# A change to a kernel

A Trainium2 kernel in raw Bass for eight cores. Each change is traced through the code before it is run; then its result is given, and at the end why.

## The inputs

From the reference program:

~~~python
kernel_name = 'mk_seq_postln_d1_jaxref_1024_541b17'
~~~

The reference program's inputs, by name, type and shape, before any split over the cores:

~~~text
L0_attn_x: float32 [8, 2048, 1024]
L0_attn_ln1_g: float32 [1024]
L0_attn_ln1_b: float32 [1024]
L0_attn_Wk: float32 [1024, 1024]
L0_attn_Wv: float32 [1024, 1024]
L0_attn_Wr: float32 [1024, 1024]
L0_attn_Wo: float32 [1024, 1024]
L0_attn_time_decay: float32 [1024]
L0_attn_time_first: float32 [1024]
L0_attn_mix_k: float32 [1024]
L0_attn_mix_v: float32 [1024]
L0_attn_mix_r: float32 [1024]
L0_attn_ln2_g: float32 [1024]
L0_attn_ln2_b: float32 [1024]
L0_attn_Wfk: float32 [1024, 4096]
L0_attn_Wfv: float32 [4096, 1024]
L0_attn_Wfr: float32 [1024, 1024]
L0_ffn_W_experts: float32 [8, 1024, 1024]
L0_ffn_b_experts: float32 [8, 1024]
L0_ffn_W_router: float32 [8, 1024]
L0_ffn_b_router: float32 [8]
~~~

## The kernel

This version passes the check below. Parts that the changes do not touch are left out, as marked.

~~~python
import numpy as np
import concourse.bass as bass
import concourse.mybir as mybir
from concourse.bass_utils import run_bass_kernel_spmd
F32 = mybir.dt.float32
BF16 = mybir.dt.bfloat16
I32 = mybir.dt.int32
U32 = mybir.dt.uint32
ALU = mybir.AluOpType
ACT = mybir.ActivationFunctionType
AX = mybir.AxisListType
D = 1024
NT = 8
L = 2048
C = 512
NC = L // C
NG = L // 128
F = 4096
E = 8
LNEPS = 1e-5
WKVEPS = 1e-8
ACT_SET_LN_EXP = 6
HT = 22
NTILE = 2 * HT
GA = 12
NA = 6
ROWW = 1552
XBO = 1024
XBW = ROWW - XBO
XGR = 6
XTR = 3
YOR = 5
NW = 5 * NC
def build_nc():
    nc = bass.Bass("TRN2", target_bir_lowering=False)
    def din(name, shape):
        return nc.dram_tensor(name, shape, F32, kind="ExternalInput").ap()
    def dint(name, shape, dt):
        return nc.dram_tensor(name, shape, dt, kind="Internal").ap()
    x_h = din("x", [L, D])
    Wk_h = din("Wk", [D, D])
    Wv_h = din("Wv", [D, D])
    Wr_h = din("Wr", [D, D])
    Wo_h = din("Wo", [D, D])
    Wfk_h = din("Wfk", [D, F])
    Wfv_h = din("Wfv", [F, D])
    Wfr_h = din("Wfr", [D, D])
    WexpT_h = din("WexpT", [E, D, D])
    cols_h = din("cols", [128, 9 * NT])
    wrt_h = din("wrt", [128, NT * E])
    bexp_h = din("b_experts", [E, D])
    brouter_h = din("b_router", [1, E])
    out_h = nc.dram_tensor("out", [L, D], F32, kind="ExternalOutput").ap()
    x2_hbm = dint("x2_hbm", [L, D], F32)
    z2_hbm = dint("z2_hbm", [L, D], BF16)
    row_hbm = dint("row_hbm", [L, ROWW], F32)
    xb_hbm = dint("xb_hbm", [L, XBW], F32)
    y_hbm = dint("y_hbm", [L, D], F32)
    wfk_b = dint("wfk_b", [D, F], BF16)
    wfv_b = dint("wfv_b", [F, D], BF16)
    wfr_b = dint("wfr_b", [D, D], BF16)
    wexp_b = dint("wexp_b", [E, D, D], BF16)
    MB = 17536
    CAP = 211808
    A0 = 12288
    cur = [0]
    def size_of(shape, dtype):
        return int(np.prod(shape[1:])) * (2 if dtype == BF16 else 4)
    def const_at(name, shape, dtype):
        off = cur[0]
        cur[0] = (off + size_of(shape, dtype) + 31) & ~31
        assert cur[0] <= A0, (name, cur[0])
        return nc.alloc_sbuf_tensor_at(name, shape, dtype, offset=MB + off)
    def at(name, shape, dtype, off):
        assert A0 + off + size_of(shape, dtype) <= CAP, (name, off)
        return nc.alloc_sbuf_tensor_at(name, shape, dtype, offset=MB + A0 + off)
# ... lines 77 to 84 left out
    ident_f = const_at("ident_f", [128, 128], F32)
    ident_b = const_at("ident_b", [128, 128], BF16)
    tri_b = const_at("tri_b", [128, 128], BF16)
    ones_b = const_at("ones_b", [128, 128], BF16)
# ... lines 89 to 92 left out
    carB = const_at("carB", [128, NT], F32)
    st = [const_at(f"st{i}", [128, 12], F32) for i in range(2)]
    mv = [const_at(f"mv{i}", [128, 2], F32) for i in range(2)]
    ngm = [const_at(f"ngm{i}", [128, 1], F32) for i in range(2)]
    rs = [const_at(f"rs{i}", [128, 2], F32) for i in range(2)]
    st2 = [const_at(f"stb{i}", [128, 12], F32) for i in range(2)]
    mv2 = [const_at(f"mvb{i}", [128, 2], F32) for i in range(2)]
# ... lines 100 to 148 left out
    tok_f = const_at("tok_f", [128, HT], F32)
    tok_u = [const_at(f"tok_u{r}", [128, HT], U32) for r in range(2)]
    g1, b1, g2, b2, mk, mvv, mr, td, tf = [cols[:, i * NT:(i + 1) * NT] for i in range(9)]
    Wk_sb = at("Wk_sb", [128, NT * D], BF16, 0)
# ... lines 153 to 160 left out
    XP = C + 2
# ... lines 162 to 169 left out
    xw = [at(f"xw{i}", [128, D], F32, 186400 + 4096 * i) for i in range(2)]
    z2 = [at(f"z2{i}", [128, D], BF16, 194592 + 2048 * i) for i in range(2)]
    Wfv_s = [at(f"Wfv_s{h}", [128, 32 * C], BF16, 32768 * h) for h in range(2)]
    wring = [at("wr0", [128, NT * D], BF16, 65536), at("wr1", [128, NT * D], BF16, 90112)]
    ym = at("ym", [128, NT * C], BF16, 81920)
    z2in = at("z2in", [128, 4 * D], BF16, 106496)
    yn = at("yn", [128, NT * XP], BF16, 114688)
    rr = [at(f"rr{i}", [128, D], BF16, 122912 + 2048 * i) for i in range(4)]
    kk = [at(f"kk{j}", [128, C], BF16, 131104 + 1024 * j) for j in range(32)]
    RB4 = 4 * ROWW
    x3 = [at(f"x3_{i}", [128, ROWW], F32, 163872 + RB4 * i) for i in range(4)]
    x3b = [t.bitcast(BF16)[:, 2 * XBO + 32:2 * ROWW] for t in x3]
    t1 = [at(f"t1_{i}", [128, C], F32, 188704 + 2048 * i) for i in range(2)]
    rrt = t1 + [at("rrt2", [128, C], F32, 192800)]
    xh = t1
    x3T = at("x3T", [128, D], F32, 194848)
    Wxp = [at(f"Wxp{k}", [128, E * D], BF16, 16384 * k) for k in range(NT)]
    KORD = [4, 5, 6, 0, 1, 2, 3, 7]
    XGO = [131104 + RB4 * i for i in range(4)] + [163872, 163872 + RB4]
    xr_ = [at(f"xrow{i}", [128, ROWW], F32, o) for i, o in enumerate(XGO)]
    xg = [t.bitcast(BF16)[:, 2 * XBO + 32:2 * ROWW] for t in xr_]
    xgT = [at(f"xgT{i}", [128, D], BF16, 131104 + 4 * RB4 + 2048 * i) for i in range(XTR)]
    yo = [at(f"yo{i}", [128, D], F32, o) for i, o in enumerate((188704, 192800, 176288, 180384, 184480))]
    bank = [nc.alloc_psum_tensor(f"bank{i}", [128, 512], F32) for i in range(8)]
    Tb = [bank[i].bitcast(BF16) for i in range(2)]
    Tf = [bank[0], bank[1]]
    KB, VB, RB, WB = bank[2], bank[3], bank[4], [bank[6], bank[7]]
    KKB, RRB, FB = [bank[2], bank[3]], [bank[4], bank[5]], [bank[6], bank[7]]
    YB = [[bank[2 + 2 * i], bank[3 + 2 * i]] for i in range(3)]
    def yb(t):
        return YB[2 * (t % 2)] if t < NA else YB[(1, 0, 2)[(t - NA) % 3]]
    def sem(name):
        return nc.alloc_semaphore(name)
    col_ld, wrt_ld, br_ld, bexp_ld = sem("col_ld"), sem("wrt_ld"), sem("br_ld"), sem("bexp_ld")
    const, cdve, ewc = sem("const"), sem("cdve"), sem("ewc")
    wk_ld = [sem(f"wk_ld{h}") for h in range(2)]
    wv_ld = [sem(f"wv_ld{h}") for h in range(2)]
    wr_ld = [sem(f"wr_ld{h}") for h in range(2)]
    wo_ld = sem("wo_ld")
    wfk_ca = [sem(f"wfk_ca{q}") for q in range(4)]
    wfv_ca = [sem(f"wfv_ca{q}") for q in range(4)]
# ... lines 211 to 221 left out
    wev, bn2, z2s = sem("wev"), sem("bn2"), sem("z2s")
    ring_ld = [sem(f"ring_ld{i}") for i in range(2)]
    wfv_ld = [sem(f"wfv_ld{q}") for q in range(4)]
    z2in_ld = sem("z2in_ld")
    s_ld = [sem(f"s_ld{i}") for i in range(4)]
    xh_ld = [sem(f"xh_ld{i}") for i in range(2)]
    ynz, yms, xas = sem("ynz"), sem("yms"), sem("xas")
    kkmm, relu, sq = sem("kkmm"), sem("relu"), sem("sq")
    rrmm, rre, rrs = sem("rrmm"), sem("rre"), sem("rrs")
    ffmm, ffe, x3a, bn3, x3n, x3c = sem("ffmm"), sem("ffe"), sem("x3a"), sem("bn3"), sem("x3n"), sem("x3c")
    row_st = [sem(f"row_st{i}") for i in range(4)]
    lgm, negs, exs = sem("lgm"), sem("negs"), sem("exs")
    rwds, rwtm, rwts, biasm, biase = (
        sem("rwds"), sem("rwtm"), sem("rwts"), sem("biasm"), sem("biase"))
    cums, ohqs, mtm, mts = sem("cums"), sem("ohqs"), sem("mtm"), sem("mts")
    cntm, sels, selm, idxs = sem("cntm"), sem("sels"), sem("selm"), sem("idxs")
    wx_ld = [sem(f"wx_ld{k}") for k in range(NT)]
    xg_ld = [sem(f"xg_ld{i}") for i in range(XGR)]
    yg_ld = [sem(f"yg_ld{i}") for i in range(XGR)]
    xtp, xte, pmm, yev, bn4, lno = sem("xtp"), sem("xte"), sem("pmm"), sem("yev"), sem("bn4"), sem("lno")
    y_st = [sem(f"y_st{i}") for i in range(YOR)]
    o_st = [sem(f"o_st{i}") for i in range(YOR)]
    def rows_of(h, g):
        return h[g * 128:(g + 1) * 128, :]
    def xtile(g):
        return xr[g - 2] if g in (2, 3) else xl[g % 2]
    def xtile_ld(g):
        return (xl_ld[g], 16) if g < 4 else (xl_ld[g % 2], 16 * (g // 2))
    def xnc(d, o, w):
        return xn[:, d * XP + o: d * XP + o + w]
    def ync(d, o, w):
        return yn[:, d * XP + o: d * XP + o + w]
    def blk(t, d):
        return t[:, d * C:(d + 1) * C]
    def wq(t, kt, o, w):
        return t[:, kt * D + o: kt * D + o + w]
    def halves(t, h):
        return t[:, h * C:(h + 1) * C]
    def u_ff(c, d):
        if c == 0:
            return 32 + d
        return 24 + 16 * c + (d if d < 6 else d + 2)
    def u_rt(g, h):
        c, i = g // 4, g % 4
        if c == NC - 1:
            return 40 + 16 * c + 2 * i + h
        return 40 + 16 * c + (6 if i == 0 else 8 + 2 * i) + h
    FFORD = [[(k // 2, k % 2) for k in range(8)]] * (NC - 1) + [
        [(0, 0), (0, 1), (1, 0), (1, 1), (2, 0), (3, 0), (2, 1), (3, 1)]]
    def ff_k(c, k):
        i, h = FFORD[c][k]
        return 4 * c + i, h
    def stages(c, idx):
        if c == NC - 1:
            return [(idx - o, 4 * c + i) for i, o in enumerate((2, 4, 7, 8)) if 0 <= idx - o <= 5]
        out = []
        for i in range(3, -1, -1):
            pos = idx - 2 * i - 2
            if 0 <= pos <= 6 and pos != 3:
                out.append((pos if pos < 3 else pos - 1, 4 * c + i))
        return out
    def lg_bank(g):
        return FB[0] if g < 12 and g % 4 > 1 else KKB[0]
    def mt_bank(g):
        if g == NG - 1:
            return RRB[1], 256
        return FB[1] if g < 12 and g % 4 else KKB[1], 0
    def attn_t(c, d):
        lo = 2 if c == 0 else 0
        if c + 1 < NC and lo <= d < lo + 4:
            return [(c + 1, 2 * (d - lo)), (c + 1, 2 * (d - lo) + 1)]
        return []
    def attn_mix(c, d):
        if c + 1 == NC:
            return []
        if c == 0:
            return [[], [], [0], [1, 2], [3, 4], [5], [6], [7]][d]
        return [[0], [1], [2], [3], [4], [5], [6, 7], []][d]
# ... lines 300 to 303 left out
    def sq_src(h, off, w, n):
        return bass.AP(h.tensor, off, [[w, 128], [128 * w, NT], [1, n]])
    def sq_dst(t, o, n):
        return bass.AP(t, o, [[NT * D, 128], [D, NT], [1, n]])
    def load_xl(e, g):
        if g > 5:
            e.wait_ge(zs, g - 1)
        elif g > 3:
            e.wait_ge(zs, g - 3)
        e.dma_start(xtile(g)[:], rows_of(x_h, g)).then_inc(xtile_ld(g)[0], 16)
    def load_xr(e, g):
        if g > 1:
            e.wait_ge(wev, 2 * (g - 1))
        else:
            e.wait_ge(zs, 3 + g)
        e.dma_start(xr[g % 2][:], rows_of(x_h, g)).then_inc(xr_ld[g % 2], 16)
    def store_x2(e, g):
        e.wait_ge(wev, 2 * (g + 1))
        e.dma_start(rows_of(x2_hbm, g), xw[g % 2][:]).then_inc(x2_st[g % 2], 16)
    def store_z2(e, g):
        e.wait_ge(z2s, g + 1)
        e.dma_start(rows_of(z2_hbm, g), z2[g % 2][:]).then_inc(z2_st[g % 2], 16)
    def load_wfv(e, q, h):
        e.dma_start(bass.AP(Wfv_s[h], q * 8 * C, [[32 * C, 128], [C, 8], [1, C]]),
                    bass.AP(wfv_b.tensor, q * 8 * 128 * D + h * C, [[D, 128], [128 * D, 8], [1, C]])
                    ).then_inc(wfv_ld[q], 16)
# ... lines 330 to 376 left out
    def load_ring(e, w):
# ... lines 378 to 387 left out
        else:
            e.wait_ge(wfr_ca, 16)
            src = sq_src(wfr_b, 0, D, D)
        e.dma_start(sq_dst(wring[w % 2], 0, D), src).then_inc(ring_ld[w % 2], 16)
    def load_s(e, g):
        if g > 3:
            e.wait_ge(row_st[g % 4], 32 * (g // 4))
        e.wait_ge(x2_st[g % 2], 16 * (g // 2 + 1))
        e.dma_start(x3[g % 4][:, 0:D], rows_of(x2_hbm, g)).then_inc(s_ld[g % 4], 16)
    def load_xh(e, g):
        if g % 4 == 0 and g:
            e.wait_ge(x3a, 2 * g)
        for h in range(2):
            n = 2 * g + h
            if n > 1:
                e.wait_ge(xas, n - 1)
            e.dma_start(xh[h][:], x_h[g * 128:(g + 1) * 128, h * C:(h + 1) * C]).then_inc(xh_ld[h], 16)
    def store_row(e, g):
        e.wait_ge(biase, 2 * (g + 1))
        e.dma_start(rows_of(row_hbm, g), x3[g % 4][:]).then_inc(row_st[g % 4], 16)
        e.dma_start(rows_of(xb_hbm, g), x3[g % 4][:, XBO:ROWW]).then_inc(row_st[g % 4], 16)
    def load_z2in(e, c):
        e.wait_ge(tp, u_ff(c - 1, 7) + 1)
        for i in range(2):
            e.wait_ge(z2_st[i], 16 * 2 * (c + 1))
        e.dma_start(bass.AP(z2in, 0, [[4 * D, 128], [D, 4], [1, D]]),
                    bass.AP(z2_hbm.tensor, c * C * D, [[D, 128], [128 * D, 4], [1, D]])).then_inc(z2in_ld, 16)
# ... lines 415 to 440 left out
                load_plane(e, 7, 0, E // 2)
            if c + 1 < NC:
                store_row(e, 4 * c)
    def load_plane(e, k, lo, hi):
        e.dma_start(bass.AP(Wxp[k], lo * D, [[E * D, 128], [D, hi - lo], [1, D]]),
                    bass.AP(wexp_b.tensor, lo * D * D + k * 128 * D, [[D, 128], [D * D, hi - lo], [1, D]])
                    ).then_inc(wx_ld[k], 16)
    def moe_sync(e):
        e.wait_ge(ffmm, 30)
        for k in range(2):
            load_plane(e, k, 0, E)
        e.wait_ge(ffmm, 32)
        for k in range(2, 4):
            load_plane(e, k, 0, E)
        e.wait_ge(ffe, 32)
        load_plane(e, 7, E // 2, E)
        for g in range(12, 16):
            store_row(e, g)
        for i in range(YOR):
            e.wait_ge(o_st[i], 16 * sum(1 for t in range(HT, NTILE) if t % YOR == i))
    def pe_attn_t(e, c, d):
        n = 8 * c + d
        if d == 0:
            e.wait_ge(zs, 4 * (c + 1))
        if n > 1:
            e.wait_ge(te, n - 1)
        for i in range(4):
            m = e.transpose(Tb[n % 2][:, i * 128:(i + 1) * 128], z[i][:, d * 128:(d + 1) * 128], ident_b[:])
        m.then_inc(tp, 1)
    def pe_ff_t(e, c, d):
        n = u_ff(c, d)
        if d == 0:
            e.wait_ge(z2in_ld, 16 * (c + 1))
        e.wait_ge(te, n - 1)
        for i in range(4):
            m = e.transpose(Tb[n % 2][:, i * 128:(i + 1) * 128], z2in[:, i * D + d * 128: i * D + d * 128 + 128],
                            ident_b[:])
        m.then_inc(tp, 1)
    def pe_group(e, out, lhs, rhs, n, s, ready=None):
        for kt in range(n):
            if ready is not None:
                e.wait_ge(ready, kt + 1)
            m = e.matmul(out, lhs(kt), rhs(kt), start=(kt == 0), stop=(kt == n - 1))
        m.then_inc(s, 1)
    def pe_wo(e, c, d):
        n = 8 * c + d
        i, h = d // 2, d % 2
        if d == 0:
            e.wait_ge(ws, 8 * (c + 1))
            if c == 0:
                e.wait_ge(wo_ld, 16)
        if n > 1:
            e.wait_ge(wev, n - 1)
        pe_group(e, WB[h][:], lambda kt: wr_[c % 2][:, kt * C + i * 128: kt * C + i * 128 + 128],
                 lambda kt: wq(Wo_sb, kt, h * C, C), NT, womm)
    def pe_attention(e):
        for d in range(NT):
            pe_attn_t(e, 0, d)
        for c in range(NC):
            par = c % 2
            for d in range(NT):
# ... lines 502 to 506 left out
                if n:
                    e.wait_ge(eks, n)
                pe_group(e, KB[:], lambda kt: wq(Wk_sb, kt, d * 128, 128), lambda kt: blk(xm_k[par], kt), NT, kmm,
                         mixk if n == 0 else None)
                if c == 0 and d % 4 == 0:
                    e.wait_ge(wv_ld[d // 4], 16)
# ... lines 513 to 588 left out
    def pe_ff(e):
        for c in range(NC):
# ... lines 591 to 621 left out
            for k in range(8):
                n = 8 * c + k
                i, h = k // 2, k % 2
                if n > 1:
                    e.wait_ge(rre, n - 1)
                pe_group(e, RRB[h][:], lambda kt: ync(kt, 1 + i * 128, 128), lambda kt: wq(wring[w % 2], kt, h * C, C),
                         NT, rrmm)
            for k in range(8):
# ... lines 630 to 643 left out
                for s, g in stages(c, k):
                    pe_stage(e, s, g)
                if c == NC - 1 and k == 0:
                    pe_select_a(e)
    def pe_select_a(e):
        e.wait_ge(sels, 1)
        e.wait_ge(mts, GA)
        e.wait_ge(rre, 32)
        e.matmul(RRB[1][:, 48:48 + NA], mtab[:, 0:128], sel_a[:], start=True, stop=True)
        e.matmul(RRB[1][0:1, 56:56 + NA], ecol[:], sel_a[:], start=True, stop=True).then_inc(selm, 1)
    def pe_select_b(e):
        e.wait_ge(sels, 2)
        e.wait_ge(mts, NG)
        e.matmul(RRB[1][:, 64:64 + HT - NA], mtab[:, 0:128], sel_0[:], start=True, stop=True)
        e.matmul(RRB[1][:, 88:88 + HT], mtab[:, 128:256], sel_1[:], start=True, stop=True)
        e.matmul(RRB[1][0:1, 256:256 + HT - NA], ecol[:], sel_0[:], start=True, stop=True)
        e.matmul(RRB[1][0:1, 288:288 + HT], ecol[:], sel_1[:], start=True, stop=True).then_inc(selm, 1)
    def pe_xt(e, t):
        e.wait_ge(xg_ld[t % XGR], 16 * (t // XGR + 1))
        if t > 1:
            e.wait_ge(xte, t - 1)
        for kt in range(NT):
            m = e.transpose(Tb[t % 2][:, kt * 128:(kt + 1) * 128], xg[t % XGR][:, kt * 128:(kt + 1) * 128], ident_b[:])
        m.then_inc(xtp, 1)
    def pe_tile(e, t):
        e.wait_ge(xte, t + 1)
        if t == 0:
            e.wait_ge(negs, NG)
            e.wait_ge(mts, NG - 1)
        elif t == 1:
            e.wait_ge(ffe, 32)
        elif t < NA:
            e.wait_ge(yev, 2 * (t - 1))
        elif t == NA:
            e.wait_ge(biase, 2 * NG)
            e.wait_ge(idxs, 2)
        else:
            e.wait_ge(yev, 2 * (t - 2))
        with e.register() as slot_reg:
            e.reg_load(slot_reg, eoff_i[0:1, t:t + 1])
            start = e.snap(slot_reg, donate=True, min_val=0, max_val=(E - 1) * D)
            kept = []
            for i, kt in enumerate(KORD):
                if t == 0:
                    e.wait_ge(wx_ld[kt], 32 if kt == 7 else 16)
                for h in range(2):
                    m = e.matmul(yb(t)[h][:], xgT[t % XTR][:, kt * 128:(kt + 1) * 128],
                                 Wxp[kt][:, bass.ds(start + h * C, C)], start=(i == 0), stop=(i == NT - 1))
                    addr = int(m.ins.ins[0].regref.split("_")[-1])
                    e.free_register(bass.RegisterHandle("PE_tmp_%d" % addr, mybir.EngineType.PE))
                    if i == 0:
                        kept += [addr - 2] if h == 0 else [addr - 4, addr - 2]
            m.then_inc(pmm, 1)
            for r in kept:
                e.free_register(bass.RegisterHandle("PE_tmp_%d" % r, mybir.EngineType.PE))
    def pe_moe(e):
        for idx in range(8, 14):
            for s, g in stages(NC - 1, idx):
                pe_stage(e, s, g)
            if idx == 9:
# ... lines 704 to 706 left out
                pe_xt(e, 1)
            elif idx == 10:
                pe_tile(e, 0)
            elif idx == 11:
                pe_tile(e, 1)
                pe_select_b(e)
                pe_xt(e, 2)
        for t in range(2, NTILE):
            if t + 1 < NTILE:
                pe_xt(e, t + 1)
            pe_tile(e, t)
    def pe_prog(e):
        e.wait_ge(cdve, 1)
        pe_attention(e)
        e.wait_ge(cdve, 3)
        e.wait_ge(const, NCONST)
        pe_ff(e)
        pe_moe(e)
    def act_ln_small(e, mvt, rst, ngt):
        e.activation(rst[:, 0:1], mvt[:, 1:2], ACT.Ln, bias=lneps[:, 0:1])
        e.drain()
        e.activation(rst[:, 0:1], rst[:, 0:1], ACT.Exp, scale=-0.5)
        e.drain()
        e.activation(rst[:, 1:2], ngt[:, 0:1], ACT.Identity, scale=rst[:, 0:1])
        e.drain()
    def act_z(e, g):
        e.wait_ge(bn1, g + 1)
        act_ln_small(e, mv[g % 2], rs[g % 2], ngm[g % 2])
        if g % 4 == 0 and g:
            e.wait_ge(tp, 8 * (g // 4))
        e.activation(z[g % 4][:], xtile(g)[:], ACT.Identity, scale=rs[g % 2][:, 0:1],
                     bias=rs[g % 2][:, 1:2]).then_inc(zs, 1)
    def act_evac(e, c, d):
        n = 8 * c + d
        e.wait_ge(tp, n + 1)
        if c:
            e.wait_ge(mix, 8 * (c - 1) + d + 1)
            e.copy(xnc(d, 0, 1), xnc(d, C, 1))
            e.drain()
        e.activation(xnc(d, 1, C), Tb[n % 2][:, 0:C], ACT.Identity, scale=g1[:, d:d + 1],
                     bias=b1[:, d:d + 1]).then_inc(te, 1)
    def act_ff_evac(e, c, d):
        n = u_ff(c, d)
# ... lines 750 to 758 left out
        e.activation(ync(d, 1, C), Tb[n % 2][:, 0:C], ACT.Identity, scale=g2[:, d:d + 1],
                     bias=b2[:, d:d + 1]).then_inc(te, 1)
    def act_z2(e, g):
        e.wait_ge(bn2, g + 1)
        act_ln_small(e, mv2[g % 2], rs2[g % 2], ngm2[g % 2])
        if g > 1:
            e.wait_ge(z2_st[g % 2], 16 * (g // 2))
        e.activation(z2[g % 2][:], xw[g % 2][:], ACT.Identity, scale=rs2[g % 2][:, 0:1],
                     bias=rs2[g % 2][:, 1:2]).then_inc(z2s, 1)
    def act_ek(e, n):
        e.wait_ge(kmm, n + 1)
        if n > 1:
            e.wait_ge(scb, n - 1)
        e.activation(ek[n % 2][:], KB[:], ACT.Exp).then_inc(eks, 1)
    def act_lnb(e, n):
        e.wait_ge(scb, n + 1)
        e.copy(carB[:, n % NT: n % NT + 1], Bs[n % 2][:, C - 1:C]).then_inc(carb, 1)
        e.drain()
        e.activation(Bs[n % 2][:], Bs[n % 2][:], ACT.Ln, bias=wkveps[:, 0:1]).then_inc(lnb, 1)
    def act_q(e, n):
        e.wait_ge(rmm, n + 1)
        if n > 1:
            e.wait_ge(ws, n - 1)
        e.activation(qs[n % 2][:], RB[:], ACT.Exp, scale=-1.0).then_inc(qes, 1)
        e.drain()
        e.activation(qs[n % 2][:], qs[n % 2][:], ACT.Ln, bias=1.0).then_inc(l1s, 1)
    def act_rc(e, n):
        e.wait_ge(lsum, n + 1)
        e.activation(qs[n % 2][:], qs[n % 2][:], ACT.Exp, scale=-1.0).then_inc(rcs, 1)
    def act_attention(e):
        for d in range(NT):
# ... lines 790 to 813 left out
    def act_stage(e, s, g):
        if s == 0:
            if g:
                e.wait_ge(lgm, g)
            for h in range(2):
                u = u_rt(g, h)
                e.wait_ge(tp, u + 1)
                e.copy(x3T[:, h * C:(h + 1) * C], Tf[u % 2][:]).then_inc(te, 1)
        elif s == 1:
            e.wait_ge(negs, g + 1)
            e.activation(ex8[:], mx8[:], ACT.Exp, bias=negm[:, 0:1]).then_inc(exs, 1)
    def act_ln3(e, g):
        e.wait_ge(bn3, g + 1)
        act_ln_small(e, mv2[g % 2], rs2[g % 2], ngm2[g % 2])
        e.activation(x3[g % 4][:, 0:D], x3[g % 4][:, 0:D], ACT.Identity, scale=rs2[g % 2][:, 0:1],
                     bias=rs2[g % 2][:, 1:2]).then_inc(x3n, 1)
    def act_ff(e):
        for c in range(NC):
            for j in range(32):
                n = 32 * c + j
                e.wait_ge(kkmm, n + 1)
                if j == 0 and c:
                    e.wait_ge(ffmm, 8 * c)
                e.activation(kk[j][:], KKB[n % 2][:], ACT.Relu, scale=0.5).then_inc(relu, 1)
                if c and j % 4 == 3:
                    for s, g in stages(c - 1, 8 + j // 4):
                        act_stage(e, s, g)
            for s in range(8 + 2):
                e.drain()
                if s < 8:
# ... lines 844 to 846 left out
                    e.wait_ge(rrmm, n + 1)
                    e.activation(rrt[s % 3][:], RRB[s % 2][:], ACT.Exp, scale=-1.0).then_inc(rre, 1)
                if 1 <= s < 9:
                    e.activation(rrt[(s - 1) % 3][:], rrt[(s - 1) % 3][:], ACT.Ln, bias=1.0)
                if s >= 2:
                    k = s - 2
                    e.activation(halves(rr[k // 2], k % 2), rrt[k % 3][:], ACT.Exp, scale=-1.0).then_inc(rrs, 1)
            for k in range(8):
                if k < 4 and c + 1 < NC:
# ... lines 856 to 864 left out
    def act_moe(e):
        def evac(t):
            e.wait_ge(xtp, t + 1)
            if t >= XTR:
                e.wait_ge(pmm, t - XTR + 1)
            e.copy(xgT[t % XTR][:], Tb[t % 2][:]).then_inc(xte, 1)
        evac(0)
        for t in range(NTILE):
            if t + 1 < NTILE:
                evac(t + 1)
            if t > HT + 1:
                act_fin(e, t - 2)
        for t in range(NTILE - 2, NTILE):
            act_fin(e, t)
    def act_fin(e, t):
        k = t - HT
        e.wait_ge(bn4, k + 1)
        act_ln_small(e, mv[k % 2], rs[k % 2], ngm[k % 2])
        e.activation(yo[t % YOR][:], yo[t % YOR][:], ACT.Identity, scale=rs[k % 2][:, 0:1],
                     bias=rs[k % 2][:, 1:2]).then_inc(lno, 1)
    def act_prog(e):
        e.add_instruction(mybir.InstLoadActFuncSet(
            name=e.bass.get_next_instruction_name(), act_func_set_id=ACT_SET_LN_EXP, ins=[], outs=[]))
        e.wait_ge(const, 3)
        for g in range(4):
            act_z(e, g)
        e.wait_ge(const, NCONST)
        e.wait_ge(col_ld, 16)
        e.activation(tdtmp[:], td, ACT.Exp)
        e.drain()
        e.activation(ew_c[:], tdtmp[:], ACT.Exp, scale=-1.0).then_inc(ewc, 1)
        e.activation(etf_c[:], tf, ACT.Exp).then_inc(ewc, 1)
        act_attention(e)
        act_ff(e)
        act_moe(e)
    def dve_stats(e, src, stt, mvt, ngt, s):
        e.bn_stats(stt[:, 0:6], src[:, 0:C])
        e.bn_stats(stt[:, 6:12], src[:, C:D])
        e.drain()
        e.bn_aggr(mvt[:], stt[:])
        e.drain()
        e.tensor_scalar(ngt[:], mvt[:, 0:1], -1.0, None, ALU.mult).then_inc(s, 1)
    def dve_ln1(e, g):
        s, v = xtile_ld(g)
        e.wait_ge(s, v)
        if g > 1:
            e.wait_ge(zs, g - 1)
        dve_stats(e, xtile(g), st[g % 2], mv[g % 2], ngm[g % 2], bn1)
    def mix_one(e, dst, m, c, d, s):
        e.scalar_tensor_tensor(blk(dst[c % 2], d), blk(xm_r[c % 2], d), m[:, d:d + 1], xnc(d, 0, C),
                               ALU.mult, ALU.add).then_inc(s, 1)
    def dve_dx(e, c, d):
        e.wait_ge(te, 8 * c + d + 1)
        if c > 1 and d == 0:
            e.wait_ge(rmm, 8 * (c - 1))
        e.tensor_tensor(blk(xm_r[c % 2], d), xnc(d, 1, C), xnc(d, 0, C), ALU.subtract)
        e.drain()
    def dve_mix(e, c, d):
        dve_dx(e, c, d)
        mix_one(e, xm_k, mk, c, d, mixk)
        mix_one(e, xm_v, mvv, c, d, mixv)
        mix_one(e, xm_r, mr, c, d, mix)
    def dve_scan(e, n):
# ... lines 928 to 940 left out
        else:
            ia, ib = carA[:, d:d + 1], carB[:, d:d + 1]
            e.wait_ge(carb, 8 * (c - 1) + d + 1)
        e.tensor_tensor_scan(Bs[n % 2][:], ew_b, ek[n % 2][:], ib, ALU.mult, ALU.add).then_inc(scb, 1)
        e.tensor_tensor_scan(As[n % 2][:], ew_b, pp[n % 2][:], ia, ALU.mult, ALU.add)
    def dve_lsum(e, n):
        e.wait_ge(lnb, n + 1)
        e.wait_ge(l1s, n + 1)
        e.tensor_tensor(qs[n % 2][:], qs[n % 2][:], Bs[n % 2][:], ALU.add).then_inc(lsum, 1)
    def dve_w(e, n):
        c, d = n // NT, n % NT
        e.wait_ge(rcs, n + 1)
        if c > 1 and d == 0:
            e.wait_ge(womm, 8 * (c - 1))
        e.tensor_copy(carA[:, d:d + 1], As[n % 2][:, C - 1:C])
        e.tensor_tensor(blk(wr_[c % 2], d), As[n % 2][:], qs[n % 2][:], ALU.mult).then_inc(ws, 1)
    def dve_resid(e, c, d):
# ... lines 958 to 960 left out
        if h == 0:
            e.wait_ge(xr_ld[g % 2], 16 * (g // 2 + 1))
            if g > 1:
                e.wait_ge(z2s, g - 1)
                e.wait_ge(x2_st[g % 2], 16 * (g // 2))
        e.tensor_tensor(halves(xw[g % 2], h), WB[h][:], halves(xr[g % 2], h), ALU.add).then_inc(wev, 1)
        e.drain()
        e.bn_stats(st2[g % 2][:, 6 * h:6 * h + 6], halves(xw[g % 2], h))
        if h == 1:
            e.drain()
            e.bn_aggr(mv2[g % 2][:], st2[g % 2][:])
            e.drain()
            e.tensor_scalar(ngm2[g % 2][:], mv2[g % 2][:, 0:1], -1.0, None, ALU.mult).then_inc(bn2, 1)
    def dve_ym(e, c, d):
        n = u_ff(c, d)
        e.wait_ge(te, n + 1)
        if c and d == 0:
            e.wait_ge(kkmm, 32 * c)
        e.tensor_tensor(blk(ym, d), ync(d, 1, C), ync(d, 0, C), ALU.add).then_inc(yms, 1)
    def dve_attention(e):
        for d in range(NT):
# ... lines 982 to 1006 left out
    def dve_stage(e, s, g):
        if s == 1:
# ... lines 1009 to 1016 left out
            e.drain()
            e.tensor_scalar(negm[:], mx8[:, 0:1], -1.0, None, ALU.mult).then_inc(negs, 1)
            e.max_index(ix8[:], mx8[:], lg[:])
            e.drain()
# ... lines 1021 to 1038 left out
            e.drain()
            e.scalar_tensor_tensor(rwd[:], o12[:, 0:8], pw[:, 0:1], rwd[:], ALU.mult, ALU.add).then_inc(rwds, 1)
        elif s == 2:
            oht = oh[g % 2]
# ... lines 1043 to 1046 left out
            e.tensor_copy(rwT_b[g % 3][:], RRB[1][0:8, 128:256]).then_inc(rwts, 1)
            e.tensor_tensor(cum[:], cum[:], oht[:], ALU.add).then_inc(cums, 1)
            e.drain()
            e.tensor_reduce(rank[:], bass.AP(t16, 0, [[16, 128], [8, 2], [1, 8]]), AX.X, ALU.add)
# ... lines 1051 to 1073 left out
        elif s == 3:
# ... lines 1075 to 1079 left out
            bk, o = mt_bank(g)
            e.tensor_tensor(mtab[:], bk[:, o:o + 256], mtab[:], ALU.add).then_inc(mts, 1)
        elif s > 3:
            h = s - 4
            e.wait_ge(biasm, 2 * g + h + 1)
            e.wait_ge(x3c, g + 1)
            e.tensor_tensor(halves(x3[g % 4], h), RRB[0][:, 0:C], halves(x3[g % 4], h), ALU.add).then_inc(biase, 1)
    def by_expert(t, o, n):
        return bass.AP(t, o, [[t.shape[1], 128], [8, n], [1, 8]])
    def eq_by(n):
        return bass.AP(eqm, 0, [[8, 128], [0, n], [1, 8]])
    def dve_index_a(e):
# ... lines 1092 to 1115 left out
        e.drain()
        e.tensor_scalar(sel_a[:], iota_f[:, 0:NA], pos2[:, 0:1], None, ALU.is_equal).then_inc(sels, 1)
    def dve_index_b(e):
        e.drain()
# ... lines 1120 to 1146 left out
        e.tensor_scalar(sel_0[:], iota_f[:, 0:HT - NA], pos2[:, 0:1], None, ALU.is_equal)
        e.tensor_scalar(sel_1[:], iota_f[:, 0:HT], pos2[:, 1:2], None, ALU.is_equal).then_inc(sels, 1)
    def dve_tok(e, r, lo, hi, o):
        e.tensor_scalar(tok_f[:, 0:hi - lo], RRB[1][:, o:o + hi - lo], -1.0, 4096.0, ALU.mult, ALU.add)
        e.drain()
        return e.tensor_copy(tok_u[r][:, lo:hi], tok_f[:, 0:hi - lo])
    def dve_lists_a(e):
        e.wait_ge(selm, 1)
        e.tensor_copy(eoff_i[0:1, 0:NA], RRB[1][0:1, 56:56 + NA])
        dve_tok(e, 0, 0, NA, 48).then_inc(idxs, 1)
    def dve_lists_b(e):
        e.wait_ge(selm, 2)
        e.tensor_copy(eoff_i[0:1, NA:HT], RRB[1][0:1, 256:256 + HT - NA])
        e.tensor_copy(eoff_i[0:1, HT:2 * HT], RRB[1][0:1, 288:288 + HT])
        dve_tok(e, 0, NA, HT, 64)
        e.drain()
        dve_tok(e, 1, 0, HT, 88).then_inc(idxs, 1)
    def dve_ff(e):
        for c in range(NC):
# ... lines 1166 to 1171 left out
            for k in range(8):
# ... lines 1173 to 1177 left out
                if n > 1:
                    e.wait_ge(x3a, n - 1)
                e.tensor_tensor(t1[n % 2][:], FB[n % 2][:], halves(rr[g % 4], h), ALU.mult).then_inc(ffe, 1)
                e.wait_ge(x3a, n + 1)
                e.bn_stats(st2[g % 2][:, 6 * h:6 * h + 6], halves(x3[g % 4], h))
                if h == 1:
                    if g > 1:
                        e.wait_ge(x3n, g - 1)
                    e.drain()
                    e.bn_aggr(mv2[g % 2][:], st2[g % 2][:])
                    e.drain()
                    e.tensor_scalar(ngm2[g % 2][:], mv2[g % 2][:, 0:1], -1.0, None, ALU.mult).then_inc(bn3, 1)
                if c + 1 < NC and k < 4:
                    for d in range(2 * k, 2 * k + 2):
                        dve_ym(e, c + 1, d)
                for s, g in stages(c, k):
                    dve_stage(e, s, g)
                if c == NC - 1 and k == 0:
                    dve_lists_a(e)
    def dve_out(e, t):
        r, k = (0, t) if t < HT else (1, t - HT)
        for h in range(2):
            if h == 0:
                e.wait_ge(pmm, t + 1)
                if t >= HT:
                    e.wait_ge(yg_ld[t % XGR], 16 * sum(1 for q in range(HT, t + 1) if q % XGR == t % XGR))
                if t == 2:
                    e.wait_ge(row_st[2], 32 * 4)
                elif t == 3:
                    e.wait_ge(row_st[3], 32 * 4)
                if t >= YOR:
                    p = t - YOR
                    if p < HT:
                        e.wait_ge(y_st[t % YOR], 16 * (p // YOR + 1))
                    else:
                        e.wait_ge(o_st[t % YOR], 16 * sum(1 for q in range(HT, p + 1) if q % YOR == t % YOR))
            e.scalar_tensor_tensor(halves(yo[t % YOR], h), yb(t)[h][:], xr_[t % XGR][:, D + r:D + r + 1],
                                   halves(xr_[t % XGR], h), ALU.mult, ALU.add).then_inc(yev, 1)
        if r:
            if k > 1:
                e.wait_ge(lno, k - 1)
            e.drain()
            dve_stats(e, yo[t % YOR], st[k % 2], mv[k % 2], ngm[k % 2], bn4)
    def dve_moe(e):
        for idx in range(8, 14):
            for s, g in stages(NC - 1, idx):
                dve_stage(e, s, g)
            if idx == 11:
                dve_out(e, 0)
                dve_lists_b(e)
        for t in range(1, NTILE):
            dve_out(e, t)
    def dve_prog(e):
        e.wait_ge(const, 2)
        e.tensor_scalar(ident_b[:], iota_f[:], iota_p[:, 0:1], None, ALU.is_equal).then_inc(cdve, 1)
        for g in range(4):
            dve_ln1(e, g)
        e.tensor_scalar(ident_f[:], iota_f[:], iota_p[:, 0:1], None, ALU.is_equal).then_inc(cdve, 1)
        e.tensor_scalar(tri_b[:], iota_f[:], iota_p[:, 0:1], None, ALU.is_gt).then_inc(cdve, 1)
        e.wait_ge(const, NCONST)
        e.wait_ge(col_ld, 16)
        e.tensor_copy(ppart[:], iota_p[:])
        e.tensor_scalar(negp[:], iota_p[:], -1.0, None, ALU.mult)
        e.drain()
        e.tensor_single_scalar(eq_i[:], ppart[:], 4, ALU.arith_shift_right)
        e.drain()
        e.tensor_copy(eq_f[:], eq_i[:])
        e.drain()
        e.scalar_tensor_tensor(jq[:], eq_f[:], -16.0, iota_p[:], ALU.mult, ALU.add)
        e.tensor_scalar(eqm[:], iota_f[:, 0:8], eq_f[:, 0:1], None, ALU.is_equal)
        e.tensor_scalar(ecol[:], eq_f[:], float(D), None, ALU.mult)
        dve_attention(e)
        dve_ff(e)
        dve_moe(e)
    NCONST = 10
    def cast_load(e, dst, src, s):
        e.dma_start(dst, src).then_inc(s, 16)
    def pool_casts(e, k):
        if k < 4:
            cast_load(e, bass.AP(wfk_b.tensor, k * D, [[F, D], [1, D]]), bass.AP(Wfk_h.tensor, k * D, [[F, D], [1, D]]),
                      wfk_ca[k])
        elif k == 4:
            cast_load(e, wfr_b, Wfr_h, wfr_ca)
        elif k < 9:
            q = k - 5
            cast_load(e, wfv_b[q * D:(q + 1) * D, :], Wfv_h[q * D:(q + 1) * D, :], wfv_ca[q])
        else:
            ex = k - 9
            cast_load(e, wexp_b[ex], WexpT_h[ex], exp_ca)
    def pool_attention(e):
# ... lines 1268 to 1278 left out
        for i in range(4):
            e.memset(x3[i][:, D:XBO + 16], 0.0)
    def pool_xadd(e, g):
        e.wait_ge(s_ld[g % 4], 16 * (g // 4 + 1))
        for h in range(2):
            e.wait_ge(xh_ld[h], 16 * (g + 1))
            e.tensor_tensor(halves(x3[g % 4], h), xh[h][:], halves(x3[g % 4], h), ALU.add).then_inc(xas, 1)
    def pool_ff(e):
        for c in range(NC):
# ... lines 1288 to 1293 left out
            for k in range(8):
                n = 8 * c + k
                g, h = ff_k(c, k)
                e.wait_ge(ffe, n + 1)
                e.tensor_tensor(halves(x3[g % 4], h), t1[n % 2][:], halves(x3[g % 4], h), ALU.add).then_inc(x3a, 1)
                if n == 31:
                    pool_first(e)
                if h == 1:
                    e.wait_ge(x3n, g + 1)
                    e.tensor_copy(x3b[g % 4], x3[g % 4][:, 0:D]).then_inc(x3c, 1)
    def gather_row(e, t, last):
        e.indirect_dma_start(xr_[t % XGR][:], None, row_hbm[0:last, :],
                             bass.IndirectOffsetOnAxis(tok_u[0][:, t:t + 1], 0),
                             bounds_check=last - 1, oob_is_err=False).then_inc(xg_ld[t % XGR], 16)
    def pool_first(e):
        e.wait_ge(idxs, 1)
        for i in range(4):
            e.wait_ge(row_st[i], 32 * (GA // 4))
        e.wait_ge(ffmm, 32)
        for t in range(2):
            gather_row(e, t, GA * 128)
    def pool_moe(e):
        last_row = e.to_reg(L - 1)
        def gather_x(t):
            e.indirect_dma_start(xr_[t % XGR][:, XBO:ROWW], None, xb_hbm,
                                 bass.IndirectOffsetOnAxis(tok_u[1][:, t - HT:t - HT + 1], 0),
                                 bounds_check=last_row, oob_is_err=False).then_inc(xg_ld[t % XGR], 16)
        def gather_y(t):
            e.indirect_dma_start(xr_[t % XGR][:, 0:D], None, y_hbm,
                                 bass.IndirectOffsetOnAxis(tok_u[1][:, t - HT:t - HT + 1], 0),
                                 bounds_check=last_row, oob_is_err=False).then_inc(yg_ld[t % XGR], 16)
        def scatter(h, s, t):
            r, k = (0, t) if t < HT else (1, t - HT)
            e.indirect_dma_start(h, bass.IndirectOffsetOnAxis(tok_u[r][:, k:k + 1], 0), yo[t % YOR][:], None,
                                 bounds_check=last_row, oob_is_err=False).then_inc(s[t % YOR], 16)
        for t in range(2, NA):
            if t > 3:
                e.wait_ge(row_st[t - 4], 32 * 4)
            gather_row(e, t, GA * 128)
        e.wait_ge(idxs, 2)
        for t in range(HT):
            e.wait_ge(yev, 2 * (t + 1))
            scatter(y_hbm, y_st, t)
            if t == 0:
                for i in range(4):
                    e.wait_ge(row_st[i], 32 * 4)
            if t + XGR < HT:
                gather_row(e, t + XGR, L)
            else:
                gather_x(t + XGR)
        for i in range(YOR):
            e.wait_ge(y_st[i], 16 * sum(1 for q in range(HT) if q % YOR == i))
        for t in range(HT, HT + XGR):
            gather_y(t)
        for t in range(HT, NTILE):
            if t + XGR < NTILE:
                e.wait_ge(yev, 2 * (t + 1))
                gather_x(t + XGR)
                gather_y(t + XGR)
            if t > HT:
                e.wait_ge(lno, t - HT)
                scatter(out_h, o_st, t - 1)
        e.wait_ge(lno, HT)
        scatter(out_h, o_st, NTILE - 1)
    def pool_prog(e):
        e.iota(iota_f[:], [[1, 128]], channel_multiplier=0, allow_small_or_imprecise_dtypes=True).then_inc(const, 1)
        e.iota(iota_p[:], [[1, 1]], channel_multiplier=1, allow_small_or_imprecise_dtypes=True).then_inc(const, 1)
        e.memset(lneps[:], LNEPS).then_inc(const, 1)
        for h in range(2):
            for dst, src, s in [(Wk_sb, Wk_h, wk_ld), (Wv_sb, Wv_h, wv_ld), (Wr_sb, Wr_h, wr_ld)]:
                cast_load(e, sq_dst(dst, h * C, C), sq_src(src, h * C, D, C), s[h])
        cast_load(e, sq_dst(Wo_sb, 0, D), sq_src(Wo_h, 0, D, D), wo_ld)
        cast_load(e, bexp_sb[:], bexp_h, bexp_ld)
        e.memset(wkveps[:], WKVEPS).then_inc(const, 1)
        e.memset(ones_b[:], 1.0).then_inc(const, 1)
        e.memset(ones8[:], 1.0).then_inc(const, 1)
        e.memset(cum[:], 0.0).then_inc(const, 1)
        e.memset(bass.AP(xn, 0, [[NT * XP, 128], [XP, NT], [1, 1]]), 0.0).then_inc(const, 1)
        e.memset(mtab[:], 0.0).then_inc(const, 1)
        e.memset(a16[:], 0.0).then_inc(const, 1)
        pool_attention(e)
        pool_ff(e)
        pool_moe(e)
    with nc.Block() as blkk:
        @blkk.sync
        def _(eng):
            sync_prog(eng)
        @blkk.gpsimd
        def _(eng):
            pool_prog(eng)
        @blkk.tensor
        def _(eng):
            pe_prog(eng)
        @blkk.vector
        def _(eng):
            dve_prog(eng)
        @blkk.scalar
        def _(eng):
            act_prog(eng)
# ... lines 1393 to 1396 left out
    def col(name):
        return np.asarray(inputs[name]).reshape(NT, 128).T
# ... lines 1399 to 1426 left out
~~~

## The check

Each version is built for the chip and then run in the instruction-level simulator with its race detector on. The run must end, and the outputs must be finite and agree with the reference within bounds. A version can fail by a data race, a semaphore race, a deadlock, NaN or inf, wrong values, a read of memory that it has not written, or a refusal by the build. The simulator fills memory that was never written with NaN and refuses most reads of bytes that still belong to an earlier tile.

## Change 1, to the kernel above

~~~diff
--- before.py
+++ after.py
@@ -27,9 +27,9 @@
 ROWW = 1552
 XBO = 1024
 XBW = ROWW - XBO
-XGR = 6
+XGR = 8
 XTR = 3
-YOR = 5
+XBR = 4
 NW = 5 * NC
 def build_nc():
     nc = bass.Bass("TRN2", target_bir_lowering=False)
@@ -55,7 +55,7 @@
     z2_hbm = dint("z2_hbm", [L, D], BF16)
     row_hbm = dint("row_hbm", [L, ROWW], F32)
     xb_hbm = dint("xb_hbm", [L, XBW], F32)
-    y_hbm = dint("y_hbm", [L, D], F32)
+    y_hbm = dint("y_hbm", [L, ROWW], F32)
     wfk_b = dint("wfk_b", [D, F], BF16)
     wfv_b = dint("wfv_b", [F, D], BF16)
     wfr_b = dint("wfr_b", [D, D], BF16)
@@ -185,11 +185,12 @@
     x3T = at("x3T", [128, D], F32, 194848)
     Wxp = [at(f"Wxp{k}", [128, E * D], BF16, 16384 * k) for k in range(NT)]
     KORD = [4, 5, 6, 0, 1, 2, 3, 7]
-    XGO = [131104 + RB4 * i for i in range(4)] + [163872, 163872 + RB4]
+    XGO = [131104 + RB4 * i for i in range(4)] + [163872 + RB4 * i for i in range(4)]
     xr_ = [at(f"xrow{i}", [128, ROWW], F32, o) for i, o in enumerate(XGO)]
     xg = [t.bitcast(BF16)[:, 2 * XBO + 32:2 * ROWW] for t in xr_]
     xgT = [at(f"xgT{i}", [128, D], BF16, 131104 + 4 * RB4 + 2048 * i) for i in range(XTR)]
-    yo = [at(f"yo{i}", [128, D], F32, o) for i, o in enumerate((188704, 192800, 176288, 180384, 184480))]
+    xbuf = [at(f"xbuf{i}", [128, XBW], F32, 188704 + 4 * XBW * i) for i in range(XBR)]
+    xbg = [t.bitcast(BF16)[:, 32:2 * XBW] for t in xbuf]
     bank = [nc.alloc_psum_tensor(f"bank{i}", [128, 512], F32) for i in range(8)]
     Tb = [bank[i].bitcast(BF16) for i in range(2)]
     Tf = [bank[0], bank[1]]
@@ -237,10 +238,10 @@
     cntm, sels, selm, idxs = sem("cntm"), sem("sels"), sem("selm"), sem("idxs")
     wx_ld = [sem(f"wx_ld{k}") for k in range(NT)]
     xg_ld = [sem(f"xg_ld{i}") for i in range(XGR)]
-    yg_ld = [sem(f"yg_ld{i}") for i in range(XGR)]
+    xb_ld = [sem(f"xb_ld{i}") for i in range(XBR)]
     xtp, xte, pmm, yev, bn4, lno = sem("xtp"), sem("xte"), sem("pmm"), sem("yev"), sem("bn4"), sem("lno")
-    y_st = [sem(f"y_st{i}") for i in range(YOR)]
-    o_st = [sem(f"o_st{i}") for i in range(YOR)]
+    y_st = [sem(f"y_st{i}") for i in range(XGR)]
+    o_st = [sem(f"o_st{i}") for i in range(XGR)]
     def rows_of(h, g):
         return h[g * 128:(g + 1) * 128, :]
     def xtile(g):
@@ -456,8 +457,8 @@
         load_plane(e, 7, E // 2, E)
         for g in range(12, 16):
             store_row(e, g)
-        for i in range(YOR):
-            e.wait_ge(o_st[i], 16 * sum(1 for t in range(HT, NTILE) if t % YOR == i))
+        for i in range(XGR):
+            e.wait_ge(o_st[i], 16 * sum(1 for t in range(HT, NTILE) if t % XGR == i))
     def pe_attn_t(e, c, d):
         n = 8 * c + d
         if d == 0:
@@ -659,11 +660,16 @@
         e.matmul(RRB[1][0:1, 256:256 + HT - NA], ecol[:], sel_0[:], start=True, stop=True)
         e.matmul(RRB[1][0:1, 288:288 + HT], ecol[:], sel_1[:], start=True, stop=True).then_inc(selm, 1)
     def pe_xt(e, t):
-        e.wait_ge(xg_ld[t % XGR], 16 * (t // XGR + 1))
+        if HT <= t < HT + XBR:
+            e.wait_ge(xb_ld[t - HT], 16)
+            src = xbg[t - HT]
+        else:
+            e.wait_ge(xg_ld[t % XGR], 16 * (t // XGR + 1))
+            src = xg[t % XGR]
         if t > 1:
             e.wait_ge(xte, t - 1)
         for kt in range(NT):
-            m = e.transpose(Tb[t % 2][:, kt * 128:(kt + 1) * 128], xg[t % XGR][:, kt * 128:(kt + 1) * 128], ident_b[:])
+            m = e.transpose(Tb[t % 2][:, kt * 128:(kt + 1) * 128], src[:, kt * 128:(kt + 1) * 128], ident_b[:])
         m.then_inc(xtp, 1)
     def pe_tile(e, t):
         e.wait_ge(xte, t + 1)
@@ -880,8 +886,8 @@
         k = t - HT
         e.wait_ge(bn4, k + 1)
         act_ln_small(e, mv[k % 2], rs[k % 2], ngm[k % 2])
-        e.activation(yo[t % YOR][:], yo[t % YOR][:], ACT.Identity, scale=rs[k % 2][:, 0:1],
-                     bias=rs[k % 2][:, 1:2]).then_inc(lno, 1)
+        row = xr_[t % XGR][:, 0:D]
+        e.activation(row, row, ACT.Identity, scale=rs[k % 2][:, 0:1], bias=rs[k % 2][:, 1:2]).then_inc(lno, 1)
     def act_prog(e):
         e.add_instruction(mybir.InstLoadActFuncSet(
             name=e.bass.get_next_instruction_name(), act_func_set_id=ACT_SET_LN_EXP, ins=[], outs=[]))
@@ -1199,25 +1205,15 @@
         for h in range(2):
             if h == 0:
                 e.wait_ge(pmm, t + 1)
-                if t >= HT:
-                    e.wait_ge(yg_ld[t % XGR], 16 * sum(1 for q in range(HT, t + 1) if q % XGR == t % XGR))
-                if t == 2:
-                    e.wait_ge(row_st[2], 32 * 4)
-                elif t == 3:
-                    e.wait_ge(row_st[3], 32 * 4)
-                if t >= YOR:
-                    p = t - YOR
-                    if p < HT:
-                        e.wait_ge(y_st[t % YOR], 16 * (p // YOR + 1))
-                    else:
-                        e.wait_ge(o_st[t % YOR], 16 * sum(1 for q in range(HT, p + 1) if q % YOR == t % YOR))
-            e.scalar_tensor_tensor(halves(yo[t % YOR], h), yb(t)[h][:], xr_[t % XGR][:, D + r:D + r + 1],
-                                   halves(xr_[t % XGR], h), ALU.mult, ALU.add).then_inc(yev, 1)
+                e.wait_ge(xg_ld[t % XGR], 16 * (t // XGR + 1))
+            row = halves(xr_[t % XGR], h)
+            e.scalar_tensor_tensor(row, yb(t)[h][:], xr_[t % XGR][:, D + r:D + r + 1], row,
+                                   ALU.mult, ALU.add).then_inc(yev, 1)
         if r:
             if k > 1:
                 e.wait_ge(lno, k - 1)
             e.drain()
-            dve_stats(e, yo[t % YOR], st[k % 2], mv[k % 2], ngm[k % 2], bn4)
+            dve_stats(e, xr_[t % XGR], st[k % 2], mv[k % 2], ngm[k % 2], bn4)
     def dve_moe(e):
         for idx in range(8, 14):
             for s, g in stages(NC - 1, idx):
@@ -1315,46 +1311,51 @@
     def pool_moe(e):
         last_row = e.to_reg(L - 1)
         def gather_x(t):
-            e.indirect_dma_start(xr_[t % XGR][:, XBO:ROWW], None, xb_hbm,
+            e.indirect_dma_start(xbuf[t - HT][:], None, xb_hbm,
+                                 bass.IndirectOffsetOnAxis(tok_u[1][:, t - HT:t - HT + 1], 0),
+                                 bounds_check=last_row, oob_is_err=False).then_inc(xb_ld[t - HT], 16)
+        def gather_y(t):
+            e.indirect_dma_start(xr_[t % XGR][:], None, y_hbm,
                                  bass.IndirectOffsetOnAxis(tok_u[1][:, t - HT:t - HT + 1], 0),
                                  bounds_check=last_row, oob_is_err=False).then_inc(xg_ld[t % XGR], 16)
-        def gather_y(t):
-            e.indirect_dma_start(xr_[t % XGR][:, 0:D], None, y_hbm,
-                                 bass.IndirectOffsetOnAxis(tok_u[1][:, t - HT:t - HT + 1], 0),
-                                 bounds_check=last_row, oob_is_err=False).then_inc(yg_ld[t % XGR], 16)
-        def scatter(h, s, t):
-            r, k = (0, t) if t < HT else (1, t - HT)
-            e.indirect_dma_start(h, bass.IndirectOffsetOnAxis(tok_u[r][:, k:k + 1], 0), yo[t % YOR][:], None,
-                                 bounds_check=last_row, oob_is_err=False).then_inc(s[t % YOR], 16)
+        def stored(t):
+            if t < HT:
+                e.wait_ge(y_st[t % XGR], 16 * (t // XGR + 1))
+            else:
+                e.wait_ge(o_st[t % XGR], 16 * sum(1 for q in range(HT, t + 1) if q % XGR == t % XGR))
         for t in range(2, NA):
             if t > 3:
                 e.wait_ge(row_st[t - 4], 32 * 4)
             gather_row(e, t, GA * 128)
         e.wait_ge(idxs, 2)
+        for i in range(XBR):
+            e.memset(xbuf[i][:], 0.0)
         for t in range(HT):
             e.wait_ge(yev, 2 * (t + 1))
-            scatter(y_hbm, y_st, t)
+            e.indirect_dma_start(y_hbm, bass.IndirectOffsetOnAxis(tok_u[0][:, t:t + 1], 0), xr_[t % XGR][:], None,
+                                 bounds_check=last_row, oob_is_err=False).then_inc(y_st[t % XGR], 16)
             if t == 0:
                 for i in range(4):
                     e.wait_ge(row_st[i], 32 * 4)
-            if t + XGR < HT:
-                gather_row(e, t + XGR, L)
-            else:
-                gather_x(t + XGR)
-        for i in range(YOR):
-            e.wait_ge(y_st[i], 16 * sum(1 for q in range(HT) if q % YOR == i))
-        for t in range(HT, HT + XGR):
+            if t + 6 < HT:
+                if t > 1:
+                    stored(t - 2)
+                gather_row(e, t + 6, L)
+            elif t + 6 < HT + XBR:
+                gather_x(t + 6)
+        for i in range(XGR):
+            e.wait_ge(y_st[i], 16 * sum(1 for q in range(HT) if q % XGR == i))
+        for t in range(HT, HT + 5):
             gather_y(t)
-        for t in range(HT, NTILE):
-            if t + XGR < NTILE:
-                e.wait_ge(yev, 2 * (t + 1))
-                gather_x(t + XGR)
-                gather_y(t + XGR)
+        for t in range(HT, NTILE + 1):
             if t > HT:
                 e.wait_ge(lno, t - HT)
-                scatter(out_h, o_st, t - 1)
-        e.wait_ge(lno, HT)
-        scatter(out_h, o_st, NTILE - 1)
+                e.indirect_dma_start(out_h, bass.IndirectOffsetOnAxis(tok_u[1][:, t - 1 - HT:t - HT], 0),
+                                     xr_[(t - 1) % XGR][:, 0:D], None,
+                                     bounds_check=last_row, oob_is_err=False).then_inc(o_st[(t - 1) % XGR], 16)
+            if t + 5 < NTILE:
+                stored(t - 3)
+                gather_y(t + 5)
     def pool_prog(e):
         e.iota(iota_f[:], [[1, 128]], channel_multiplier=0, allow_small_or_imprecise_dtypes=True).then_inc(const, 1)
         e.iota(iota_p[:], [[1, 1]], channel_multiplier=1, allow_small_or_imprecise_dtypes=True).then_inc(const, 1)
~~~

### Trace

1. The hunks in order:
 - XGR goes from 6 to 8, YOR goes, and XBR=4 arrives.
 - y_hbm becomes [L, 1552].
 - xr_ gets slots 4..7 at 163872+6208i. yo is removed. xbuf0..3 and its bf16 view xbg start at 188704.
 - yg_ld becomes xb_ld[4]; xg_ld, y_st and o_st have 8 entries.
 - moe_sync's last waits count by XGR.
 - pe_xt reads xbg for tiles 22..25 and xg otherwise.
 - act_fin normalizes xr_ in place.
 - dve_out accumulates into xr_ in place. It loses the yg_ld, row_st[2], row_st[3], y_st and o_st waits and gains an xg_ld wait.
 - pool_moe gets memsets, whole-row y scatters and gathers, `stored`, and lookaheads of 6 and 5.

2. Space. RB4 = 6208. Slots 0..3 cover 131104..155936, xgT runs to 162080, and slots 4..7 cover 163872..188704, exactly x3[0..3]. Each xbuf takes 4*528 = 2112 bytes, so xbuf ends at 197152. With A0 that is 209440, and CAP is 211808. xbuf lies over t1 (188704..192800), rrt2 (192800..194848) and the front of x3T. xbg is `[:, 32:2 * XBW]`, 1024 columns, which pe_xt needs.

3. Can the memset of xbuf hit live t1, rrt2 or x3T? It follows `e.wait_ge(idxs, 2)`. That increment follows selm 2, and pe_select_b waits `mts, NG` and sels 2, after group 15's logits have been consumed. x3T is therefore finished. t1's last reader is Pool's own n=31 add, and DVE waited for its `x3a` increment before it raised `idxs`. That add waited for ffe 32, whose inputs are the rr halves made from rrt. The exact rrs wait in dve_ff is left out; the printed dependency is that ffe reads rr. Closed.

4. First use of slots. pool_first gathers tiles 0 and 1; the loop gathers 2..5, with tiles 4 and 5 waiting `row_st[t - 4]` at 128 for x3[0] and x3[1]. Slots 6 and 7 (x3[2], x3[3]) are first filled at t=0 and t=1 as tiles 6 and 7, after Pool has waited all four row_st at 128. The removed row_st waits in dve_out protected yo's overlap with x3; DVE now writes only the gathered slot, whose xg_ld follows those waits.

5. Round 0 trips.
 - t=0 scatters slot 0 and gathers tile 6. t=2 waits stored(0), y_st[0] >= 16, and gathers tile 8 into slot 0.
 - t=10 waits stored(8), y_st[0] >= 32, and gathers tile 16 into slot 0.
 - t=15 waits stored(13), y_st[5] >= 32, and gathers tile 21 into slot 5.
 xg_ld[5] then stands at 48 for tiles 5, 13 and 21, matching `16 * (t // XGR + 1)`. Before a second increment of one y_st is issued, the earlier one has been waited for, so no two share a semaphore in flight. The old slot's PE and DVE reads precede yev, and its DMA read precedes y_st.

6. Does the scatter send whole, initialized rows? row_hbm columns 1024..1039 come from the memset `x3[i][:, D:XBO + 16]` plus weight writes, and 1040..1551 from x3b. DVE overwrites only 0:D. Pool waits yev, and DVE waited xg_ld first, so the other columns have landed. Column D+1 and the bf16 row therefore reach y_hbm. Full row shapes agree on both sides.

7. Round change. The y_st totals are 48 for slots 0..5 and 32 for slots 6 and 7, equal to the sums waited. Then gather_y(22..26) fill slots 6, 7, 0, 1, 2. Tile 22 expects xg_ld[6] at 48: tiles 6, 14, 22. Tile 24 expects 64: tiles 0, 8, 16, 24. Both match.

8. Round 1 trips.
 - t=22: stored(19) waits y_st[3] 48, then gather 27 enters slot 3.
 - t=25: scatter of 24 after lno 3, stored(22) waits o_st[6] 16, gather 30 enters slot 6.
 - t=38: stored(35) waits o_st[3] at 32 (27 and 35), gather 43 enters slot 3.
 - t=44: lno 22, scatter of 43.
 moe_sync's final counts use the same modulus. xbuf is not reused: gather_x runs at t=16..19 for tiles 22..25, one semaphore each.

9. Is there a cycle? ACT at trip t first does evac(t+1), which needs gather_y(t+1). Pool issues that at its trip t-4, needing lno for tile t-5 and the store of t-7. ACT has finished act_fin(t-3) by then. DVE's stats for k wait `lno, k - 1`, two tiles behind. PE tile t needs yev through tile t-3. pe_xt(26) comes before pe_tile(25) and needs only round 0's stores. No edge returns.

10. In-place operations. DVE reads PSUM, the scalar in column D+r and one half, and writes that same half, so the scalar is outside the output. `e.drain()` precedes dve_stats. act_fin waits bn4, whose increment follows stats reads and the drain inside. PE reads only bf16 columns beyond 1040, disjoint from 0:D. Pool scatters after lno. ACT and DVE operands are legal.

11. Rows beyond a list's end use an out-of-bounds index and are skipped by gathers. xr_ slots start on finite kk or x3 data, and later hold finite results. xbuf starts on zeros by memset, so its skipped rows transpose to zeros. Skipped scatters discard such rows. The in-place additions repeat at most a handful of times on these rows, so no overflow source appears.

12. Is `e.memset(xbuf[i][:], 0.0)` ordered before gather_x, which writes the same bytes? The memset has no increment and no drain. gather_x(22) is issued at t=16 on the same Pool queue, after 17 yev waits. The yev waits come from DVE and do not name the memset. The Trainium skill states that GpSimd's queue is strict FIFO per core, and that SWDGE descriptors are computed by Q7 cores; but it also warns that consecutive Pool instructions are not a barrier between those cores. Descriptor cores could in principle precede another core's memset share. Sixteen tile scatters and their completion waits lie between, though these are not a formal increment on the memset. This ordering rests on Pool's in-order execution and remains the open item; no printed line shows a failure from it.

13. Semaphore totals: removed 6 xg, 6 yg, 10 stores (22); present 8+4+16 = 28. Six more cause no visible shortage, though the hidden declarations prevent a total.

14. Weighing: slots, counts, waits and shapes all close. The riskiest new access is the gather over the memset xbuf, closed only by the Pool queue order and the long gap before `gather_x(t + 6)`. If it fails, a data race is the likely form. The forecast is a pass.

Verdict before the run: it passes the check (chance of passing: 70 in 100).

### Result

The version failed with a data race.

~~~text
RaceCondition: Single-core race (core 0)
WRITE(xbuf0_238) without proper synchronization with prior op WRITE(xbuf0_238) which is Pool instruction #131, but this WRITE is only synchronized with Pool instructions through #126. The current op is SDMA packets on SWDGE queue 0 (qPoolDynamic) engines 0,1,2,3,4,5,6,7,8,9,10,11,12,13,14,15 (#64 on engine 0).
Prior Instruction I-908 :  PL Memset out=[dt.float32@xbuf0_238_set:[[528, 128], [1, 528]]] mode=Const constant=0 
Current Instruction I-1012 :  PL DMACopy out=[dt.float32@xbuf0_238_set:[[528, 128], [1, 528]]] in=[dt.float32@xb_hbm_set:[[528, 2048], [1, 528]], dt.uint32@tok_u1_132_set:[[22, 128], [1, 1]], R[Pool_val_2047_891]] queue=qPoolDynamic mode=Copy oob_is_err=False cce_op=AluOpType.bypass single_packet=False ant_dge_precooked=False  update:S[xb_ld0]+=16
~~~

## Trying a fix

Step 12 named it as the open item: Pool #131 is the memset of xbuf0, I-1012 is `gather_x(22)` updating xb_ld0, and Pool is synchronized only through #126. A repair must let Pool wait on increments attached to all four memsets.

~~~diff
--- before.py
+++ after.py
@@ -240,4 +240,5 @@
     xg_ld = [sem(f"xg_ld{i}") for i in range(XGR)]
     xb_ld = [sem(f"xb_ld{i}") for i in range(XBR)]
+    xbz = sem("xbz")
     xtp, xte, pmm, yev, bn4, lno = sem("xtp"), sem("xte"), sem("pmm"), sem("yev"), sem("bn4"), sem("lno")
     y_st = [sem(f"y_st{i}") for i in range(XGR)]
@@ -1330,5 +1331,6 @@
         e.wait_ge(idxs, 2)
         for i in range(XBR):
-            e.memset(xbuf[i][:], 0.0)
+            e.memset(xbuf[i][:], 0.0).then_inc(xbz, 1)
+        e.wait_ge(xbz, XBR)
         for t in range(HT):
             e.wait_ge(yev, 2 * (t + 1))
~~~

Four increments, one per memset, meet the wait at XBR, so every gather_x follows all four fills. The wait needs only Pool's own earlier instructions and adds no cycle. One more semaphore is used, with the total partly hidden. The first run stopped at gather_x(22), so the y_hbm gathers, in-place normalization and the last stores are untested, but their recounted waits close. A pass is likely. Chance of passing: 86 in 100.

The patched version passed the check.

The run confirms that the race is gone and that the later gathers, stores and values check out; the patched version was not run on a chip. The patch cures the fault, but "must let Pool wait on increments attached to all four memsets" is too strong: each Q7 core works in order, so an increment on the last memset should cover all four. A wait just before the first `gather_x` would also do.

## Why change 1 failed

The deciding rule is the one in the Trainium skill: a Pool instruction's completion gates whatever waits on its semaphore, and it does not hold back the next Pool instruction. The `yev` waits report DVE work that does not depend on the memsets. Before the change `gather_x` filled part of an `xr_` slot that no memset in `pool_moe` touched. Whether a late memset ever zeroes gathered rows on a chip is not run, so harm is unclear.

The trace in hindsight. Step 12 failed. It found the right pair, saw that the memset "has no increment and no drain", and then let "Pool's in-order execution" and a long gap stand for an order, even though it quoted the warning that consecutive Pool instructions are not a barrier. "no printed line shows a failure from it" was wrong: the bare `e.memset(xbuf[i][:], 0.0)`, followed later by the indirect DMA into `xbuf[t - HT][:]`, shows it. Step 14 was then wrong to say that the waits all close; it named a data race as the likely form of a failure and still forecast a pass.

The gap in step 12 was miscounted as well. Before `gather_x(22)` there are 17 scatters, t=0 to 16, not sixteen, and completion waits only through `stored(13)`, which is 14 of them.

Step 3 covers only what the memset overwrites; step 11 credits its zeros without asking when they have landed. The slot counts, byte totals and semaphore values of steps 2, 5, 7 and 8 recount correctly, and the patched version, which leaves them alone, passed.

To carry over. When a Pool compute instruction such as a memset writes a buffer that a DMA later fills or reads, look for an increment on it, or on a later Pool compute instruction that covers it, and a wait on that increment before the DMA is issued, or, where Pool issues the DMA, for an explicit Pool drain between the two; position on the Pool queue and elapsed time do not order the two accesses.
